# A change to a kernel

A Trainium2 kernel in Tile. Each change is traced through the code before it is run; then its result is given, and at the end why.

## The inputs

From the reference program:

~~~python
kernel_name = 'mk_cond_resid_d1_seqx_r2_6301cc'
_drawn_inputs = setup_inputs
def setup_inputs(seed: int=0):
    np.random.seed(seed)
    _w = jnp.asarray
    def _rec_inputs():
        import jax
        import jax.numpy as jnp
        _rk = jax.random.key(seed)
        x = -0.0002928 + 1 * jax.random.normal(jax.random.fold_in(_rk, 1), (8, 512, 512), jnp.float32)
        _lenS = 512 - jax.random.randint(jax.random.fold_in(_rk, 7), (8,), 0, max(1, 512 // 4) + 1, jnp.int32)
        _lenS2 = 512 - jax.random.randint(jax.random.fold_in(_rk, 8), (8,), 0, max(1, 512 // 4) + 1, jnp.int32)
        cond_1024 = 0.0061147 + 1.02565 * jax.random.normal(jax.random.fold_in(_rk, 11), (8, 512), jnp.float32)
        return (x, cond_1024)
    x, cond_1024 = _rec_inputs()
    def _L0_cond_setup():
        import jax, jax.numpy as jnp
        import numpy as np
        D_MODEL = 512
        NUM_HEADS = 16
        HEAD_DIM = D_MODEL // NUM_HEADS
        def _split_heads(t):
            B, S, _ = t.shape
            return t.reshape(B, S, NUM_HEADS, HEAD_DIM).transpose(0, 2, 1, 3)
        key = jax.random.key(seed)
        ks = jax.random.split(key, 8)
        B, S = (4, 512)
        scale = 1.0 / np.sqrt(D_MODEL)
        return {'x': jax.random.normal(ks[0], (B, S, D_MODEL), jnp.float32), 'tokens': jax.random.normal(ks[1], (B, 1, D_MODEL), jnp.float32), 'Wq': jax.random.normal(ks[2], (D_MODEL, D_MODEL), jnp.float32) * scale, 'bq': jnp.zeros((D_MODEL,), jnp.float32), 'Wk': jax.random.normal(ks[3], (D_MODEL, D_MODEL), jnp.float32) * scale, 'bk': jnp.zeros((D_MODEL,), jnp.float32), 'Wv': jax.random.normal(ks[4], (D_MODEL, D_MODEL), jnp.float32) * scale, 'bv': jnp.zeros((D_MODEL,), jnp.float32)}
    _L0_cond_all = _L0_cond_setup()
    _L0_cond_in = {k: v for k, v in _L0_cond_all.items() if k in ('Wq', 'bq', 'Wk', 'bk', 'Wv', 'bv')}
    del _L0_cond_all
    return {'x': x, 'cond_1024': cond_1024, 'L0_cond_Wq': _L0_cond_in['Wq'], 'L0_cond_bq': _L0_cond_in['bq'], 'L0_cond_Wk': _L0_cond_in['Wk'], 'L0_cond_bk': _L0_cond_in['bk'], 'L0_cond_Wv': _L0_cond_in['Wv'], 'L0_cond_bv': _L0_cond_in['bv']}
def setup_inputs(seed=0):
    import zlib
    import numpy as np
    out = dict(_drawn_inputs(seed))
    spreads = {'L0_cond_bq': (0.0, 0.38), 'L0_cond_bk': (0.0, 0.8), 'L0_cond_bv': (0.0, 0.1)}
    factors = {}
    for name, (base, spread) in spreads.items():
        noise = np.random.default_rng([zlib.crc32(name.encode()), seed]).standard_normal(out[name].shape)
        drawn = base * np.exp(spread * noise) if base else spread * noise
        out[name] = jnp.asarray(drawn.astype(out[name].dtype))
    for name, factor in factors.items():
        out[name] = (out[name] * factor).astype(out[name].dtype)
    return out
~~~

## The kernel

This version passes the check below.

~~~python
import math
from contextlib import ExitStack
import concourse.bass as bass
import concourse.tile as tile
from concourse import mybir
from concourse.masks import make_identity
from concourse._compat import with_exitstack
F32 = mybir.dt.float32
BF16 = mybir.dt.bfloat16
AF = mybir.ActivationFunctionType
ALU = mybir.AluOpType
AX = mybir.AxisListType
@with_exitstack
def kernel_body(
    ctx: ExitStack,
    tc: tile.TileContext,
    x: bass.AP,
    cond: bass.AP,
    Wq: bass.AP,
    bq: bass.AP,
    Wk: bass.AP,
    bk: bass.AP,
    Wv: bass.AP,
    bv: bass.AP,
    out: bass.AP,
):
    nc = tc.nc
    P = 128
    B, S, D = x.shape
    HD = 32
    H = D // HD
    G = D // P
    HG = P // HD
    NP = HG // 2
    NS = S // P
    NC = D // P
    SCALE = 1.0 / math.sqrt(HD)
    T = B * G
    HS = S // 2
    const = ctx.enter_context(tc.tile_pool(name="const", bufs=1))
    stage = ctx.enter_context(tc.tile_pool(name="stage", bufs=3))
    xp = ctx.enter_context(tc.tile_pool(name="xp", bufs=4))
    xtp = ctx.enter_context(tc.tile_pool(name="xtp", bufs=2))
    qkp = ctx.enter_context(tc.tile_pool(name="qkp", bufs=3))
    ep = ctx.enter_context(tc.tile_pool(name="ep", bufs=13))
    op = ctx.enter_context(tc.tile_pool(name="op", bufs=2))
    ring = ctx.enter_context(tc.tile_pool(name="ring", bufs=1, space=bass.MemoryType.PSUM))
    psum = ring.tile([P, 8, 512], F32, tag="psum", name="psum")
    TURNS = [
        (7, 2, 0, 1, 3, 4, 5, 6),
        (7, 0, 3, 4, 5, 6, 1, 2),
        (3, 0, 4, 5, 1, 2, 6, 7),
        (2, 5, 0, 1, 6, 7, 3, 4),
        (7, 0, 5, 6, 3, 4, 1, 2),
        (3, 0, 4, 5, 1, 2, 6, 7),
        (4, 5, 0, 1, 6, 7, 2, 3),
        (5, 0, 6, 7, 1, 2, 3, 4),
        (2, 5, 6, 7, 3, 4, 0, 1),
        (2, 5, 3, 4, 0, 1, 6, 7),
        (2, 5, 0, 1, 6, 7, 3, 4),
        (2, 5, 6, 7, 3, 4, 0, 1),
        (2, 5, 3, 4, 6, 7, 0, 1),
    ]
    turn = [0]
    def banks(i, n=1):
        j = TURNS[turn[0]][i]
        return psum[:, j, :] if n == 1 else psum[:, j : j + n, :]
    def advance():
        turn[0] = (turn[0] + 1) % 8 if turn[0] < 8 else turn[0] + 1
    count = [0]
    def one():
        count[0] += 1
        return psum[:, (count[0] - 1) % 8, :]
    xs = {}
    def load_x(n):
        if n < B * NS:
            xs[n] = xp.tile([P, D], F32, tag="x", name=f"x_{n}")
            nc.sync.dma_start(xs[n], x[n // NS, n % NS * P : (n % NS + 1) * P, :])
    xr = {}
    def load_residual(t):
        b, g = divmod(t, G)
        xr[t] = op.tile([P, NS, P], F32, tag="xr", name=f"xr_{t}", bufs=3)
        nc.sync.dma_start(
            xr[t], x[b].rearrange("(c p) d -> p c d", p=P)[:, :, g * P : (g + 1) * P]
        )
        bias = bvb[:, g * P : (g + 1) * P].unsqueeze(1).broadcast_to([P, NS, P])
        nc.gpsimd.tensor_tensor(xr[t], xr[t], bias, ALU.add)
    ws = {}
    for n in ("v", "q", "k"):
        ws[n] = stage.tile([P, NC, D], F32, tag="w", name=f"w_{n}")
    def load_w(n, w, queue):
        wv = w.rearrange("(c p) d -> p c d", p=P)
        for c in range(NC):
            queue.dma_start(ws[n][:, c, :], wv[:, c, :])
    cond_sb = const.tile([B, D], F32, tag="cond", name="cond_sb")
    nc.sync.dma_start(cond_sb, cond)
    for n in range(NS):
        load_x(n)
    load_w("q", Wq, nc.scalar)
    load_w("k", Wk, nc.sync)
    bqk = const.tile([P, 2, NC], F32, tag="bqk", name="bqk")
    nc.sync.dma_start(bqk[:, 0, :], bq.rearrange("(c p) -> p c", p=P))
    nc.sync.dma_start(bqk[:, 1, :], bk.rearrange("(c p) -> p c", p=P))
    bvb = const.tile([P, D], F32, tag="bvb", name="bvb")
    nc.sync.dma_start(bvb, bv.rearrange("(o d) -> o d", o=1).broadcast_to([P, D]))
    load_w("v", Wv, nc.sync)
    ident = const.tile([P, P], F32, tag="ident", name="ident")
    make_identity(nc, ident)
    identb = const.tile([P, P], BF16, tag="identb", name="identb")
    nc.vector.tensor_copy(identb, ident)
    ones = const.tile([P, P], F32, tag="ones", name="ones")
    nc.vector.memset(ones, 1.0)
    onesb = const.tile([P, P], BF16, tag="onesb", name="onesb")
    nc.vector.memset(onesb, 1.0)
    split = []
    for i in range(2):
        m = const.tile([P, NS, HG, HD], BF16, tag=f"split{i}", name=f"split{i}")
        nc.vector.memset(m, 0.0)
        split.append(m)
    condT = const.tile([P, NC, HD], F32, tag="condT", name="condT")
    nc.vector.memset(condT, 0.0)
    xc = const.tile([P, 4, 2, HS], F32, tag="xc", name="xc")
    vs = [const.tile([P, NS, D], F32, tag=f"v{i}", name=f"v{i}") for i in range(2)]
    wT = {
        n: const.tile([P, NC, D], F32, tag=f"wT{n}", name=f"wT_{n}") for n in ("q", "k", "v")
    }
    def transpose_w(n, dc, pt):
        for cc in range(NC):
            nc.tensor.transpose(
                pt[:, cc * P : (cc + 1) * P], ws[n][:, dc, cc * P : (cc + 1) * P], ident
            )
        o = wT[n][:, :, dc * P : (dc + 1) * P]
        pv = pt.rearrange("p (c s) -> p c s", c=NC)
        if n == "q":
            if dc % 2:
                nc.vector.tensor_scalar(o, pv, SCALE, None, ALU.mult)
            else:
                nc.scalar.activation(o, pv, AF.Copy, scale=SCALE)
        elif dc % 2:
            nc.vector.tensor_copy(o, pv)
        else:
            nc.scalar.copy(o, pv)
    wc = {}
    def combine_w(n):
        wc[n] = stage.tile([P, 4, 2, HS], F32, tag="w", name=f"wc_{n}")
        if n == "v":
            blk = wT[n].rearrange("p k (two f) -> p k two f", two=2)
            blk = [[blk[:, j * 2 : j * 2 + 2, i, :] for j in range(2)] for i in range(2)]
            to = [wc[n][:, i, :, :] for i in range(4)]
        else:
            blk = wT[n].rearrange("p k (u two f) -> p k u two f", u=2, two=2)
            blk = [[blk[:, j * 2 : j * 2 + 2, :, i, :] for j in range(2)] for i in range(2)]
            to = [wc[n][:, i, :, :].rearrange("p k (u f) -> p k u f", u=2) for i in range(4)]
        nc.gpsimd.tensor_tensor(to[0], blk[1][0], blk[1][1], ALU.add)
        nc.gpsimd.tensor_tensor(to[1], to[0], blk[0][0], ALU.subtract)
        nc.gpsimd.tensor_tensor(to[2], blk[0][0], blk[1][0], ALU.subtract)
        nc.gpsimd.tensor_tensor(to[3], blk[0][1], to[1], ALU.subtract)
    xT = {}
    def transpose_x(n, pt, leaves=nc.vector.tensor_copy):
        b, sc = divmod(n, NS)
        if b >= B:
            return
        if sc == 0:
            xT[b] = xtp.tile([P, NC, S], F32, tag="xT", name=f"xT_{b}")
        for cc in range(NC):
            nc.tensor.transpose(
                pt[:, cc * P : (cc + 1) * P], xs[n][:, cc * P : (cc + 1) * P], ident
            )
        leaves(xT[b][:, :, sc * P : (sc + 1) * P], pt.rearrange("p (c s) -> p c s", c=NC))
        load_x(n + NS)
    def combine_x(b, half):
        if b >= B:
            return
        blk = [[xT[b][:, i * 2 : i * 2 + 2, j * HS : (j + 1) * HS] for j in range(2)] for i in range(2)]
        to = [xc[:, i, :, :] for i in range(4)]
        if half == 0:
            nc.vector.tensor_tensor(to[2], blk[1][1], blk[0][1], ALU.subtract)
            nc.vector.tensor_tensor(to[1], to[2], blk[0][0], ALU.add)
        else:
            nc.vector.tensor_tensor(to[0], blk[0][1], blk[0][0], ALU.subtract)
            nc.vector.tensor_tensor(to[3], blk[1][0], to[1], ALU.subtract)
    qkT = {}
    pairs = {}
    def pair_of(t, n):
        if (n, t // 2) not in pairs:
            pairs[n, t // 2] = qkp.tile([P, 2, S], F32, tag=n, name=f"{n}T_{t // 2}")
        return pairs[n, t // 2]
    def project_qk_part(t, n, cc, pt):
        b, g = divmod(t, G)
        nc.tensor.matmul(
            pt,
            wT[n][:, cc, g * P : (g + 1) * P],
            xT[b][:, cc, :],
            start=(cc == 0),
            stop=(cc == NC - 1),
        )
    def project_qk_end(t, n, pt):
        b, g = divmod(t, G)
        o = pair_of(t, n)[:, t % 2, :]
        add = tok[:, "qk".index(n), g, b : b + 1]
        if n == "q":
            nc.vector.tensor_scalar(o, pt, add, None, ALU.add)
        else:
            nc.scalar.activation(o, pt, AF.Identity, bias=add)
        qkT[n, t] = o
    def project_qk(t, n, pt):
        for cc in range(NC):
            project_qk_part(t, n, cc, pt)
        project_qk_end(t, n, pt)
    def project_v(n, pt):
        b, sc = divmod(n, NS)
        for cc in range(NC):
            nc.tensor.matmul(
                pt,
                xT[b][:, cc, sc * P : (sc + 1) * P],
                wT["v"][:, cc, :],
                start=(cc == 0),
                stop=(cc == NC - 1),
            )
        nc.vector.tensor_copy(vs[b % 2][:, sc, :], pt)
    MADE_OF = [("11", "11"), ("12", "21"), (3, "22"), ("22", 3), (0, 0), (1, 1), (2, 2)]
    def block_of_w(n, i, u, kc):
        f = MADE_OF[i - 1][0]
        if n == "v":
            at = slice(0, HS) if f != "22" else slice(HS, D)
            if isinstance(f, int):
                return wc[n][:, f, kc, :]
        else:
            g = u * 2 + (f == "22")
            at = slice(g * P, (g + 1) * P)
            if isinstance(f, int):
                return wc[n][:, f, kc, u * P : (u + 1) * P]
        return wT[n][:, kc + 2 * (f != "11"), at]
    def block_of_x(b, i, kc, at):
        f = MADE_OF[i - 1][1]
        if isinstance(f, int):
            return xc[:, f, kc, at]
        off = HS * (f == "22")
        return xT[b][:, kc + 2 * (f != "11"), at.start + off : at.stop + off]
    def product(n, b, u, i, pt, kcs=(0, 1), cols=None):
        for kc in kcs:
            w = block_of_w(n, i, u, kc)
            if n == "v":
                xb = block_of_x(b, i, kc, slice(u * P, (u + 1) * P))
                nc.tensor.matmul(pt, xb, w, start=(kc == kcs[0]), stop=(kc == kcs[-1]))
            else:
                xb = block_of_x(b, i, kc, cols or slice(0, HS))
                nc.tensor.matmul(pt, w, xb, start=(kc == kcs[0]), stop=(kc == kcs[-1]))
    def twice(a):
        return a.unsqueeze(1).broadcast_to([P, 2, HS])
    def halves(a):
        return a.rearrange("p (h s) -> p h s", h=2)
    def parts_of(n, b, u):
        if n == "v":
            v = vs[b % 2]
            return v[:, u::2, :HS], v[:, u + 2, :HS], v[:, u::2, HS:], v[:, u + 2, HS:]
        o = pair_of(b * G + u * 2, n)
        return halves(o[:, 0, :]), o[:, 0, HS:], halves(o[:, 1, :]), o[:, 1, HS:]
    def plus(n, b, u, g, o, pt, rest):
        if n == "v":
            nc.vector.tensor_tensor(o, pt, rest, ALU.add)
        else:
            add = tok[:, "qk".index(n), u * 2 + g, b : b + 1]
            nc.vector.scalar_tensor_tensor(o, pt, add, rest, ALU.add, ALU.add)
    def first_products(n, b, u, dens, small, at):
        one_, two_ = banks(0), banks(at)
        c1, c12, c2, c22 = parts_of(n, b, u)
        m1 = c2[:, 0, :]
        product(n, b, u, 1, one_[:, :HS])
        nc.scalar.copy(m1, one_[:, :HS])
        dens()
        small()
        product(n, b, u, 6, two_[:, :HS])
        w = P if n == "k" else HS
        product(n, b, u, 2, two_[:, HS : HS + w], (0,), slice(0, w))
        product(n, b, u, 7, one_[:, HS:])
        nc.vector.tensor_tensor(c12, two_[:, :HS], m1, ALU.add)
        nc.vector.tensor_tensor(c1[:, 0, :w], two_[:, HS : HS + w], m1[:, :w], ALU.add)
        if w < HS:
            nc.gpsimd.tensor_copy(c1[:, 0, w:], m1[:, w:])
        plus(n, b, u, 1, c22, one_[:, HS:], c12)
    def other_products(n, b, u, dens, small, at):
        dens()
        one_, two_ = banks(at[0]), banks(at[1])
        product(n, b, u, 4, one_[:, :HS])
        product(n, b, u, 5, one_[:, HS:])
        small()
        if n == "k":
            product(n, b, u, 2, two_[:, :P], (1,), slice(0, P))
            product(n, b, u, 2, two_[:, P:HS], (1, 0), slice(P, HS))
        else:
            product(n, b, u, 2, two_[:, :HS], (1,))
        product(n, b, u, 3, two_[:, HS:])
        c1, c12, c2, c22 = parts_of(n, b, u)
        nc.vector.tensor_tensor(c12, one_[:, HS:], c12, ALU.add)
        nc.vector.tensor_tensor(c2, halves(one_), twice(c22), ALU.add)
        plus(n, b, u, 0, c1, halves(two_), c1)
        if n != "v":
            for g in range(2):
                qkT[n, b * G + u * 2 + g] = pair_of(b * G + u * 2, n)[:, g, :]
    def project_pair(n, b, r, dens, small, at):
        if b >= B:
            dens()
            small()
        else:
            (first_products, other_products)[r % 2](n, b, r // 2, dens, small, at)
    nmax = {}
    sums = {}
    def open_max(t):
        if t not in nmax:
            nmax[t] = op.tile([P, NS, HG, 1], F32, tag="nmax", name=f"nmax_{t}", bufs=3)
            sums[t] = op.tile([P, NS, HG, 1], F32, tag="sums", name=f"sums_{t}", bufs=3)
    def row_max(t, qc, prs=range(NP)):
        if t >= T:
            return
        open_max(t)
        for j in range(HG):
            row_scores(t, qc, j, banks(HG + j))
        for pr in prs:
            row_max_of(t, qc, pr, banks(HG + pr * 2, 2))
    def row_scores(t, qc, j, pt):
        r = slice(j * HD, (j + 1) * HD)
        nc.tensor.matmul(
            pt,
            qkT["q", t][r, qc * P : (qc + 1) * P],
            qkT["k", t][r, :],
            start=True,
            stop=True,
        )
    def row_max_of(t, qc, pr, pt):
        nc.vector.tensor_reduce(
            nmax[t][:, qc, pr * 2 : pr * 2 + 2, 0], pt, AX.X, ALU.max, negate=True
        )
    def row_max_pair(t, qc, pr, at=2):
        open_max(t)
        for i in range(2):
            row_scores(t, qc, pr * 2 + i, banks(at + i))
        row_max_of(t, qc, pr, banks(at, 2))
    def row_max_pairs(t, of, late=()):
        open_max(t)
        for k, (qc, pr) in enumerate(of):
            for i in range(2):
                row_scores(t, qc, pr * 2 + i, banks(HG + k * 2 + i))
        row_max_of(t, *of[0], banks(HG, 2))
        for f in late:
            f()
        row_max_of(t, *of[1], banks(HG + 2, 2))
    def denominators(t, qc, prs=range(NP)):
        if t >= T - 1:
            return
        for j in [pr * 2 + i for pr in prs for i in range(2)]:
            dead = op.tile([P, S], F32, tag="dead", name=f"dead_{t}_{qc}_{j}")
            nc.scalar.activation(
                dead,
                banks(HG + j),
                AF.Exp,
                bias=nmax[t][:, qc, j, :],
                accum_out=sums[t][:, qc, j, :],
            )
    def split_max(t):
        if t >= T:
            return
        m, sp = nmax[t], split[t % 2]
        rest = op.tile([P, NS, HG, 1], F32, tag="rest", name=f"rest_{t}")
        nc.gpsimd.tensor_copy(sp[:, :, :, 0:1], m)
        nc.gpsimd.tensor_tensor(rest, m, sp[:, :, :, 0:1], ALU.subtract)
        nc.gpsimd.tensor_copy(sp[:, :, :, 1:2], rest)
        nc.gpsimd.tensor_tensor(sp[:, :, :, 2:3], rest, sp[:, :, :, 1:2], ALU.subtract)
    maxT = {}
    def transpose_max(t, bank, copy=nc.vector.tensor_copy):
        if t >= T:
            return
        pt = bank.bitcast(BF16)
        for qc in range(NS):
            nc.tensor.transpose(
                pt[:, qc * P : (qc + 1) * P],
                split[t % 2][:, qc, :, :].rearrange("p h e -> p (h e)"),
                identb,
            )
        maxT[t] = op.tile([P, S], BF16, tag="maxT", name=f"maxT_{t}")
        copy(maxT[t], pt[:, :S])
    es = {}
    def exponentials(t, kc, at=None):
        bank = [psum[:, i, :] for i in at] if at else [banks(i) for i in range(HG)]
        for j in range(HG):
            r = slice(j * HD, j * HD + 3)
            nc.tensor.matmul(bank[j], onesb[r, :], maxT[t][r, :], start=True, stop=False)
        for j in range(HG):
            r = slice(j * HD, (j + 1) * HD)
            nc.tensor.matmul(
                bank[j],
                qkT["k", t][r, kc * P : (kc + 1) * P],
                qkT["q", t][r, :],
                start=False,
                stop=True,
            )
        for pr in range(NP):
            e = ep.tile([P, 2, S], F32, tag="e", name=f"e_{t}_{kc}_{pr}")
            es[t, kc, pr] = e
            if pr == 0 or at:
                for i in range(2):
                    nc.scalar.activation(e[:, i, :], bank[pr * 2 + i], AF.Exp)
            else:
                nc.scalar.activation(e, banks(2, 2), AF.Exp)
    def times_v(t, kc, pt, chunks=range(NS)):
        b, g = divmod(t, G)
        for j in range(HG):
            nc.tensor.matmul(
                pt[j * HD : (j + 1) * HD, :],
                vs[b % 2][:, kc, (g * HG + j) * HD : (g * HG + j + 1) * HD],
                es[t, kc, j // 2][:, j % 2, :],
                start=(kc == chunks[0]),
                stop=(kc == chunks[-1]),
            )
    def times_ones(of, pt, start):
        for j in range(HG):
            nc.tensor.matmul(
                pt[j * HD : (j + 1) * HD, :],
                ones[:, :HD],
                of[j // 2][:, j % 2, :],
                start=start,
                stop=not start,
            )
    oT = {}
    def leave(t, pt):
        oT[t] = op.tile([P, S], F32, tag="oT", name=f"oT_{t}")
        nc.vector.tensor_copy(oT[t], pt)
    def weighted(t, pt):
        for kc in range(NS):
            times_v(t, kc, pt)
        leave(t, pt)
    def untranspose(o, pt):
        for qc in range(NS):
            nc.tensor.transpose(
                pt[:, qc * P : (qc + 1) * P], o[:, qc * P : (qc + 1) * P], ident
            )
    res = {}
    recs = {}
    def invert(t, den):
        recs[t] = op.tile([P, NS, HG, 1], F32, tag="rec", name=f"rec_{t}")
        nc.vector.reciprocal(recs[t], den)
    def divide(t, pt):
        res[t] = op.tile([P, NS, P], F32, tag="res", name=f"res_{t}")
        nc.vector.tensor_tensor(
            res[t].rearrange("p c (h e) -> p c h e", h=HG),
            pt.rearrange("p (c h e) -> p c h e", c=NS, h=HG),
            recs[t].broadcast_to([P, NS, HG, HD]),
            ALU.mult,
        )
    def finish(t):
        b, g = divmod(t, G)
        y = res.pop(t)
        last = nc.vector if t == T - 2 else nc.gpsimd
        last.tensor_tensor(y, y, xr.pop(t), ALU.add)
        nc.sync.dma_start(
            out[b].rearrange("(c p) d -> p c d", p=P)[:, :, g * P : (g + 1) * P], y
        )
    tok = const.tile([P, 2, NC, B], F32, tag="tok", name="tok")
    part = {}
    def condition(n, pt):
        for cc in range(NC):
            nc.tensor.matmul(pt[cc * HD : (cc + 1) * HD, :], condT[:, cc, :], wT[n][:, cc, :])
        part[n] = const.tile([P, D], F32, tag=f"part{n}", name=f"part_{n}")
        nc.scalar.copy(part[n], pt)
    def condition_end(n, pt):
        i = "qk".index(n)
        untranspose(part[n], pt)
        sum4 = const.tile([P, NC, B], F32, tag=f"sum4{n}", name=f"sum4_{n}")
        nc.vector.tensor_reduce(
            sum4,
            pt.rearrange("p (d c e) -> p d e c", d=NC, c=NC)[:, :, 0:B, :],
            AX.X,
            ALU.add,
        )
        if n == "q":
            nc.vector.tensor_scalar(bqk[:, 0, :], bqk[:, 0, :], SCALE, None, ALU.mult)
        b1 = bqk[:, i, :].unsqueeze(2).broadcast_to([P, NC, B])
        nc.vector.tensor_tensor(sum4, sum4, b1, ALU.add)
        nc.vector.tensor_tensor(tok[:, i], sum4, b1, ALU.add)
    ctx.enter_context(
        tc.manual_schedule(
            engines={
                mybir.EngineType.PE,
                mybir.EngineType.Activation,
                mybir.EngineType.DVE,
                mybir.EngineType.Pool,
            }
        )
    )
    warm = one()
    for _ in range(28):
        nc.tensor.matmul(warm[:, :P], onesb, onesb, start=True, stop=True)
    for c in range(NS):
        transpose_x(c, one())
        transpose_w("q", c, one())
        if c == 1:
            pc = one()
            for cc in range(NC):
                nc.tensor.transpose(
                    pc[:, cc * B : (cc + 1) * B], cond_sb[:, cc * P : (cc + 1) * P], ident[:B, :B]
                )
            nc.vector.tensor_copy(
                condT[:, :, 0:B], pc[:, : NC * B].rearrange("p (c b) -> p c b", b=B)
            )
    pq = one()
    for cc in range(NC):
        project_qk_part(0, "q", cc, pq)
    condition("q", one())
    for c in range(NC):
        transpose_w("k", c, one())
    condition_end("q", one())
    project_qk_end(0, "q", pq)
    condition("k", one())
    pk = one()
    for cc in range(NC):
        project_qk_part(0, "k", cc, pk)
        if cc == 1:
            condition_end("k", one())
    project_qk_end(0, "k", pk)
    transpose_w("v", 0, one())
    transpose_w("v", 1, one())
    turn[0] = 3
    def nothing():
        pass
    def burst_of_maxima(t, qc):
        row_max(t, qc)
        if qc == NS - 1:
            split_max(t)
        denominators(t, qc)
    burst_of_maxima(0, 0)
    project_qk(1, "q", banks(1))
    advance()
    burst_of_maxima(0, 1)
    project_qk(1, "k", banks(1))
    advance()
    burst_of_maxima(0, 2)
    transpose_w("v", 2, banks(0))
    transpose_w("v", 3, banks(1))
    transpose_x(NS, banks(2))
    project_qk(2, "q", banks(3))
    advance()
    burst_of_maxima(0, 3)
    for n in ("v", "q", "k"):
        combine_w(n)
    transpose_x(NS + 1, banks(0))
    project_v(0, banks(3))
    transpose_x(NS + 2, banks(1))
    project_qk(2, "k", banks(2))
    advance()
    burst_of_maxima(1, 0)
    project_v(1, banks(3))
    transpose_max(0, banks(1))
    transpose_x(NS + 3, banks(2))
    project_qk(3, "q", banks(0))
    load_residual(0)
    advance()
    half1, half2 = range(NS // 2), range(NS // 2, NS)
    parts = {}
    def first_half(t, pt):
        for kc in half1:
            times_v(t, kc, pt, half1)
        if not parts:
            parts["all"] = stage.tile([P, NC, D], F32, tag="w", name="parts")
        parts[t] = parts["all"][:, t % NC, :]
        nc.vector.tensor_copy(parts[t], pt)
    def second_half(t, pt):
        for kc in half2:
            times_v(t, kc, pt, half2)
        oT[t] = op.tile([P, S], F32, tag="oT", name=f"oT_{t}")
        nc.vector.tensor_tensor(oT[t], pt, parts[t], ALU.add)
        invert(t, sums[t])
    def output(t, pt):
        untranspose(oT[t], pt)
        divide(t, pt)
        finish(t)
    for t in range(T - 3):
        b, r = divmod(t, G)
        exponentials(t, 0)
        row_max(t + 1, 1)
        qk_of = ((t - 1) // G + 1, (t - 1) % G)
        dens = lambda: denominators(t + 1, 1)
        if r % 2:
            turn_x = lambda: transpose_x(t + NS + 3, banks(1), nc.vector.tensor_copy)
            project_pair("q", *qk_of, dens, turn_x, 3)
        else:
            transpose_x(t + NS + 3, banks(0), nc.scalar.copy)
            if t:
                project_pair("q", *qk_of, dens, nothing, (1, 3))
            else:
                dens()
                project_qk(3, "k", banks(1))
        advance()
        exponentials(t, 1)
        row_max(t + 1, 2)
        denominators(t + 1, 2)
        if t:
            invert(t - 1, sums[t - 1])
            weighted(t - 1, banks(0))
        else:
            project_v(2, banks(0))
        if r < 2:
            combine_x(b + 1, r)
        advance()
        exponentials(t, 2)
        row_max(t + 1, 3)
        split_max(t + 1)
        dens = lambda: denominators(t + 1, 3)
        if r % 2:
            project_pair("k", *qk_of, dens, lambda: output(t - 1, banks(1)), 3)
        elif t:
            project_pair("k", *qk_of, dens, nothing, (0, 2))
        else:
            dens()
            project_v(3, banks(0))
        load_residual(t + 1)
        advance()
        exponentials(t, 3)
        row_max(t + 2, 0)
        if t == T - 4:
            transpose_max(t + 1, banks(0), nc.scalar.copy)
            denominators(t + 2, 0)
            output(t - 1, banks(1))
            first_half(t, banks(3))
            break
        dens = lambda: denominators(t + 2, 0)
        def small():
            transpose_max(t + 1, banks(1))
            if t and r % 2 == 0:
                output(t - 1, banks(2))
        project_pair("v", b + 1, r, dens, small, (0, 2) if r % 2 else 3)
        advance()
    t = T - 3
    turn[0] = 8
    exponentials(t, 0)
    row_max(t + 1, 1)
    denominators(t + 1, 1)
    second_half(t - 1, banks(0))
    row_max_pair(t + 2, 0, 0)
    advance()
    exponentials(t, 1)
    row_max(t + 1, 2)
    denominators(t + 1, 2)
    output(t - 1, banks(0))
    row_max_pair(t + 2, 0, 1)
    advance()
    exponentials(t, 2)
    row_max(t + 1, 3)
    split_max(t + 1)
    denominators(t + 1, 3)
    first_half(t, banks(0))
    row_max_pair(t + 2, 1, 0)
    load_residual(t + 1)
    advance()
    exponentials(t, 3)
    row_max_pairs(
        t + 2, [(1, 1), (2, 0)], [lambda: transpose_max(t + 1, banks(0))]
    )
    load_residual(t + 2)
    advance()
    t = T - 2
    pv, pd = banks(0), banks(1)
    exponentials(t, 0)
    row_max_pairs(t + 1, [(2, 1), (3, 0)])
    second_half(t - 1, pd)
    exponentials(t, 1, (3, 4, 6, 7))
    row_max_pair(t + 1, 3, 1, HG + 2)
    split_max(t + 1)
    times_v(t, 0, pv)
    output(t - 1, pd)
    exponentials(t, 2, (3, 4, 0, 1))
    times_v(t, 1, pv)
    transpose_max(t + 1, pd)
    exponentials(t, 3, (6, 7, 3, 4))
    times_v(t, 2, pv)
    exponentials(t + 1, 0, (0, 1, 6, 7))
    times_v(t, 3, pv)
    leave(t, pv)
    invert(t, sums[t])
    t += 1
    exponentials(t, 1, (3, 4, 0, 1))
    untranspose(oT[t - 1], pd)
    divide(t - 1, pd)
    times_v(t, 0, pv)
    acc2 = stage.tile([P, NC, D], F32, tag="w", name="acc")
    acc = [acc2[:, pr * 2 : pr * 2 + 2, :] for pr in range(NP)]
    for pr in range(NP):
        nc.vector.tensor_tensor(acc[pr], es[t, 0, pr], es[t, 1, pr], ALU.add)
    exponentials(t, 2, (6, 7, 3, 4))
    times_v(t, 1, pv)
    for pr in range(NP):
        nc.vector.tensor_tensor(acc[pr], acc[pr], es[t, 2, pr], ALU.add)
    finish(t - 1)
    exponentials(t, 3, (0, 1, 6, 7))
    times_v(t, 2, pv)
    times_ones(acc, pd, True)
    times_ones([es[t, 3, pr] for pr in range(NP)], pd, False)
    times_v(t, 3, pv)
    den = stage.tile([P, NC, D], F32, tag="w", name="den")[:, 0, :]
    nc.scalar.copy(den, pd)
    oT[t] = op.tile([P, S], F32, tag="oT", name=f"oT_{t}")
    two = [slice(0, HS), slice(HS, S)]
    nc.vector.tensor_copy(oT[t][:, two[0]], pv[:, two[0]])
    nc.scalar.copy(oT[t][:, two[1]], pv[:, two[1]])
    pi, po = psum[:, 3, :], [psum[:, 4, :], psum[:, 6, :]]
    untranspose(den, pi)
    recs[t] = op.tile([P, NS, HG, 1], F32, tag="rec", name=f"rec_{t}")
    nc.vector.reciprocal(
        recs[t], pi.rearrange("p (c h e) -> p c h e", c=NS, h=HG)[:, :, :, 0:1]
    )
    res[t] = op.tile([P, NS, P], F32, tag="res", name=f"res_{t}")
    b, g = divmod(t, G)
    for i in range(2):
        cs = slice(i * 2, i * 2 + 2)
        for qc in (i * 2, i * 2 + 1):
            nc.tensor.transpose(
                po[i][:, qc * P : (qc + 1) * P], oT[t][:, qc * P : (qc + 1) * P], ident
            )
        nc.vector.tensor_tensor(
            res[t][:, cs].rearrange("p c (h e) -> p c h e", h=HG),
            po[i][:, two[i]].rearrange("p (c h e) -> p c h e", c=2, h=HG),
            recs[t][:, cs].broadcast_to([P, 2, HG, HD]),
            ALU.mult,
        )
        last = (nc.gpsimd, nc.vector)[i]
        last.tensor_tensor(res[t][:, cs], res[t][:, cs], xr[t][:, cs], ALU.add)
        (nc.sync, nc.scalar)[i].dma_start(
            out[b].rearrange("(c p) d -> p c d", p=P)[:, cs, g * P : (g + 1) * P], res[t][:, cs]
        )
_INS = [
    "x", "cond_1024", "L0_cond_Wq", "L0_cond_bq", "L0_cond_Wk", "L0_cond_bk", "L0_cond_Wv",
    "L0_cond_bv",
]
_OUTS = [((8, 512, 512), "float32")]
def kernel(**inputs):
    import numpy as _np
    import concourse.bacc as _bacc
    import concourse.tile as _tile
    from concourse import mybir as _mybir
    from concourse.bass_utils import run_bass_kernel_spmd as _run
    nc = _bacc.Bacc("TRN2", target_bir_lowering=False, num_devices=1)
    arrays, args = {}, []
    for name in _INS:
        a = _np.ascontiguousarray(inputs[name])
        arrays[f"in_{name}_dram"] = a
        args.append(nc.dram_tensor(f"in_{name}_dram", a.shape, _mybir.dt.from_np(a.dtype), kind="ExternalInput").ap())
    for i, (shape, dtype) in enumerate(_OUTS):
        dt = _mybir.dt.from_np(_np.dtype(dtype))
        args.append(nc.dram_tensor(f"out_{i}_dram", shape, dt, kind="ExternalOutput").ap())
    with _tile.TileContext(nc) as tc:
        kernel_body(tc, *args)
    r = _run(nc, [arrays], core_ids=[0])
    got = tuple(r.results[0][f"out_{i}_dram"] for i in range(len(_OUTS)))
    return got[0]
~~~

## The check

Each version is built for the chip and then run in the instruction-level simulator with its race detector on. The run must end, and the outputs must be finite and agree with the reference within bounds. A version can fail by a data race, a semaphore race, a deadlock, NaN or inf, wrong values, a read of memory that it has not written, or a refusal by the build. The simulator fills memory that was never written with NaN and refuses most reads of bytes that still belong to an earlier tile. Tile gives a tile its slot at its first write; tiles of one tag take their slots in the order in which the code first writes them, while other ready work may be reordered; a deadlock over slots is found when the kernel is built. The race detector takes semaphore waits and drains, with what follows from them, as order. Queue order serves between TensorE's matmuls and transposes, except in the row-tile case below; on another engine it does not order a compute instruction's write after an earlier compute instruction's read, whatever the distance. It also counts as data races, when nothing orders them, two engines on one PSUM bank and 32-partition quadrant, reads included; two matmuls from different row tiles of one tiling mode into one bank and quadrant; and two Pool instructions in which different Q7 cores both read or both write the same 16 partitions, the cores being counted from each operand's start partition. A wait on an engine's compute instruction covers its earlier compute instructions. Most reads of SBUF or PSUM bytes last written under another tensor's name are refused, padding included.

## Change 1, to the kernel above

~~~diff
--- before.py
+++ after.py
@@ -556,16 +556,16 @@
     advance()
     half1, half2 = range(NS // 2), range(NS // 2, NS)
     parts = {}
-    def first_half(t, pt):
-        for kc in half1:
-            times_v(t, kc, pt, half1)
+    def first_half(t, pt, of=half1):
+        for kc in of:
+            times_v(t, kc, pt, of)
         if not parts:
             parts["all"] = stage.tile([P, NC, D], F32, tag="w", name="parts")
         parts[t] = parts["all"][:, t % NC, :]
         nc.vector.tensor_copy(parts[t], pt)
-    def second_half(t, pt):
-        for kc in half2:
-            times_v(t, kc, pt, half2)
+    def second_half(t, pt, of=half2):
+        for kc in of:
+            times_v(t, kc, pt, of)
         oT[t] = op.tile([P, S], F32, tag="oT", name=f"oT_{t}")
         nc.vector.tensor_tensor(oT[t], pt, parts[t], ALU.add)
         invert(t, sums[t])
@@ -631,23 +631,28 @@
         advance()
     t = T - 3
     turn[0] = 8
+    def keep_busy(n):
+        for _ in range(n):
+            nc.tensor.matmul(banks(1)[:, :P], onesb[:HD, :], onesb[:HD, :], start=True, stop=True)
     exponentials(t, 0)
     row_max(t + 1, 1)
     denominators(t + 1, 1)
     second_half(t - 1, banks(0))
     row_max_pair(t + 2, 0, 0)
+    keep_busy(6)
     advance()
     exponentials(t, 1)
     row_max(t + 1, 2)
     denominators(t + 1, 2)
     output(t - 1, banks(0))
     row_max_pair(t + 2, 0, 1)
+    keep_busy(16)
     advance()
     exponentials(t, 2)
     row_max(t + 1, 3)
     split_max(t + 1)
     denominators(t + 1, 3)
-    first_half(t, banks(0))
+    first_half(t, banks(0), range(NS - 1))
     row_max_pair(t + 2, 1, 0)
     load_residual(t + 1)
     advance()
@@ -661,7 +666,7 @@
     pv, pd = banks(0), banks(1)
     exponentials(t, 0)
     row_max_pairs(t + 1, [(2, 1), (3, 0)])
-    second_half(t - 1, pd)
+    second_half(t - 1, pd, [NS - 1])
     exponentials(t, 1, (3, 4, 6, 7))
     row_max_pair(t + 1, 3, 1, HG + 2)
     split_max(t + 1)
~~~

### Trace

1. The hunks, in order.
- Hunk 1: `first_half` and `second_half` gain a parameter `of`, with defaults `half1` = (0,1) and `half2` = (2,3). This touches the `times_v` chunk list and its start/stop flags.
- Hunk 2a: new `keep_busy(n)` issues n matmuls into `banks(1)[:, :P]`, with both operands `onesb[:HD, :]` (bf16, [32,128]).
- Hunk 2b: `keep_busy(6)` ends turn 8 and `keep_busy(16)` ends turn 9.
- Hunk 2c: in turn 10, `first_half(29, banks(0), range(3))` now reads `es[29,0..2]` and `vs[1][:, 0..2]`.
- Hunk 3: in turn 12, `second_half(29, pd, [3])` reads only `es[29,3]`.

2. Defaults. `half1, half2` are bound on the line above the definitions. T = 8·4 = 32. The calls `first_half(28, banks(3))` and `second_half(28, banks(0))` pass no `of`, so they emit what they did before.

3. Does the new split cover each key chunk once? In `times_v`, `start=(kc == chunks[0])` and `stop=(kc == chunks[-1])`. For `range(3)`: kc=0 starts, kc=1 has neither flag, kc=2 stops. For `[3]`: kc=3 both starts and stops. Head j writes `pt[j*32:(j+1)*32, :]`, its own quadrant, so the four groups in one bank do not clear each other's bits. `parts[29]` = `parts["all"][:, 1, :]` holds chunks 0–2, and `oT[29] = pt + parts[29]` adds chunk 3. The total is still all four chunks, summed in fp32 in another order.

4. Is `es[29,2]` written before its moved read? Turn 10 opens with `exponentials(t, 2)`, which creates `es[29,2,0]` and `es[29,2,1]` and writes them with `nc.scalar.activation`. `first_half` comes four lines later. These are pool tiles, so the ScalarE-to-TensorE wait is generated from the dataflow. On TensorE the score matmuls for those exponentials come earlier in program order, so the wait points backwards and forms no cycle. `vs[1][:, 2, :]` (b = 7) was finished by the v pairs for batch 7 at t = 24..27.

5. Slots of tag `e` (bufs=13). Before the change the last read of `es[29,2,*]` was in turn 12; now it is in turn 10. `es[29,3,*]` is still last read in turn 12. No lifetime grows, so slot pressure can only fall.

6. Banks in turn 10, `(2, 5, 0, 1, 6, 7, 3, 4)`. `banks(0)` is bank 2. `exponentials(29,2)` uses banks 2, 5, 0, 1, so bank 2 holds head 0's scores, which `activation(e[:, 0, :], bank[0], Exp)` reads before `first_half` rewrites it. The extra kc=2 matmuls go into the same group in bank 2, and `tensor_copy(parts[t], pt)` follows the last of them. `row_max_pair(31,1,0)` uses banks 0 and 1, and `row_max` uses 6, 7, 3, 4. No other writer of bank 2 lies inside the group.

7. Operands of `keep_busy`. lhsT is [K=32, M=128] and rhs is [32, 128], both bf16 from partition 0. The output is [128,128] fp32, 512 bytes inside one bank, starting at partition 0. `memset(onesb, 1.0)` wrote all of `onesb` at setup. The tile position is row 0 with K=32, matching the operands' start partition. Each result is 32.0, which is finite.

8. What does bank `banks(1)` hold in turn 8? The row is `(2, 5, 6, 7, 3, 4, 0, 1)`, so it is bank 5. `exponentials(29,0)` writes it for j=1 and `activation(e[:, 1, :], bank[1], Exp)` reads it. The other work uses different banks: `row_max` and `denominators` use 3, 4, 0, 1, `second_half(28)` uses 2, and `row_max_pair(31,0,0)` uses 6, 7. Bank 5 is dead after that activation. The filler is a write after that ScalarE read, in the one tile `psum`, where same-bank pairs of two engines are serialised. The read is earlier in program order and depends on no later TensorE work.

9. Turn 9, `(2, 5, 3, 4, 0, 1, 6, 7)`, gives bank 5 again. `output(28, banks(0))` uses 2, `row_max_pair(31,0,1)` uses 3 and 4, and `row_max(30,2)` uses 0, 1, 6, 7. The Trainium skill's page "PSUM — Partial Sum Buffer" states that `first_mm` clears bits only in the bank of the output, so no neighbouring group is disturbed. No group is open in bank 5 when the filler runs.

10. Does the filler leak into the next use of bank 5? In turns 9 and 10, `matmul(bank[j], onesb[r, :], maxT[t][r, :], start=True, stop=False)` with j=1 writes all 128 partitions and 512 columns with `start=True`. It overwrites the 32.0 values before the score matmul accumulates, so none of them survive.

11. Row tiles. That same page warns that two TensorE writes from different row tiles of one tiling mode into one bank and quadrant collide, and the check does not accept queue order for such a pair. The filler is row tile 0. Bank 5's other writers are j=1, with r starting at partition 32, which is row tile 1 of the 32-row mode. There are two pairs to test in each turn.
- Exponentials j=1, then filler: the activation of step 8 waits on the j=1 score matmul, and the filler waits on that activation. The semaphore chain orders this pair.
- Filler, then the next turn's j=1 opening matmul: no other engine reads bank 5 between them.

12. Is there any wait that closes the second pair? It would need a wait by TensorE, placed after the filler and at or before the j=1 matmul, that follows from completion of the filler. The filler is the last TensorE work before `advance()`. The next TensorE instructions are the j=0 opening matmul into bank 2 and then j=1 into bank 5. In turn 9, j=0 waits on the VectorE add `tensor_tensor(oT[t], pt, parts[t])` of `second_half(28)`, which waited on `times_v` matmuls issued before the filler. In turn 10, j=0 waits on `divide(28, pt)`, which waited on the `untranspose` matmuls, also before the filler. `maxT[29]` was written at t = 28. The j=1 matmul's cross-engine dependency is the activation already waited for. None of these follows from the filler.

13. A TensorE self-wait would close it, but Tile gives two TensorE instructions queue order only, and the remedy of separate PSUM tiles per row tile does not apply, since all eight banks are one tile `psum`. In the passing code a change of row tile on a bank comes after a ScalarE or VectorE read of it. For example, bank 6 goes from j=2 of `exponentials` through its activation to `row_scores` j=0. The filler has no reader, so that link is missing. The Trainium skill does not say how a K=3 operand maps to a tiling mode. The K=32 score matmul `qkT["k", t][r, ...]` at partition 32 writes bank 5 four instructions later with no covering wait either, and it shares K=32 and M=128 with the filler.

14. Weighing. The re-split of steps 3–6 is sound, and space and slots do not grow. The filler's values are harmless. The fault is the pair formed by the `keep_busy(6)` writes from row tile 0 and the j=1 writes of `exponentials(29, 1)` from row tile 1, into bank 5, columns 0–127, all quadrants, ordered by the queue alone. It recurs at the boundary of turns 9 and 10. It depends on missing waits and not on timing, so the forecast is a reported data race at the start of turn 9.

Verdict before the run: it fails with a data race (chance of passing: 17 in 100).

### Result

The version failed with a data race.

~~~text
PsumBankConflict: PSUM bank conflict (core 0): PE WRITE(psum_79) and the earlier PE WRITE(psum_79) both use PSUM bank 5, partitions 0-31, and nothing orders them: the earlier instruction is PE instruction #3642 and engine PE is only synchronized with PE instructions through #3628. PSUM collision: two Tensor Engine matmuls from different row tiles (stationary operands at SBUF partitions 0 and 32, tiling mode 32x128) write the same PSUM bank quadrant (partitions 0-127 and 0-127) without ordering. The PE array runs different row tiles of one tiling mode concurrently; on trn2 this is NRT error 1004 (PSUM_COLLISION) at 4 or more fp32 columns per matmul and silently wrong sums at 1-2 columns.
Prior Instruction I-6075 :  PE Matmult out=[dt.float32@psum_79_set+2560:[[4096, 128], [1, 128]]] in=[dt.bfloat16@onesb_119_set:[[128, 32], [1, 128]], dt.bfloat16@onesb_119_set:[[128, 32], [1, 128]]] start_tensor_calc=True stop_tensor_calc=True tile_size=(32, 128) tile_position=(0, 0) ldweights=False 
Current Instruction I-6077 :  PE Matmult out=[dt.float32@psum_79_set+2560:[[4096, 128], [1, 512]]] in=[dt.bfloat16@maxT_29_5998_set+16384:[[512, 3], [1, 512]], dt.bfloat16@onesb_119_set+4096:[[128, 3], [1, 128]]] start_tensor_calc=True stop_tensor_calc=False tile_size=(32, 128) tile_position=(32, 0) ldweights=False 
~~~

## Trying a fix

Steps 11 to 14 found it: I-6075 is the `keep_busy(6)` filler at row tile (0, 0), I-6077 the j=1 opening matmul at (32, 0), both in bank 5, with PE synchronized only through #3628, before #3642. The filler must use its neighbours' row tile.

~~~diff
--- before.py
+++ after.py
@@ -634,5 +634,7 @@
     def keep_busy(n):
         for _ in range(n):
-            nc.tensor.matmul(banks(1)[:, :P], onesb[:HD, :], onesb[:HD, :], start=True, stop=True)
+            nc.tensor.matmul(
+                banks(1)[:, :P], onesb[HD : 2 * HD, :], onesb[HD : 2 * HD, :], start=True, stop=True
+            )
     exponentials(t, 0)
     row_max(t + 1, 1)
~~~

Both fillers now start at partition 32. In turns 8 to 10 `banks(1)` is bank 5, written otherwise only by head j=1 from that row tile, so queue order serves before and after each filler. K, the output, the count and the value 32.0 stay, and `memset` covers those rows of `onesb`. The remaining risk is a fault in the re-split that the first report hid; steps 3 to 6 make that unlikely. Chance of passing: 94 in 100.

The patched version passed the check.

The run confirms that moving the filler to partition 32 clears the report at both turn boundaries; the patched version was not run on a chip. The patch cures the fault: filler and head j=1 now share a row tile. It gives up neither part of the change and adds no wait. The try's sentence that the filler "must" use its neighbours' row tile is stricter than the rule: a semaphore wait between the filler and the j=1 matmul that follows from the filler's completion would also order the pair. The message names no loop, so tying I-6075 to `keep_busy(6)` is an inference from the order of the boundaries. Nowhere else needs mending.

## Why change 1 failed

The rule is in the message and in the Trainium skill's page "PSUM — Partial Sum Buffer": different row tiles of one tiling mode may not write one bank and quadrant at once, and software must order them. Before the change, `activation(e[:, i, :], bank[pr * 2 + i], AF.Exp)` read the bank after each set of writes, and the next writer waited on it. On a chip (not run), an overlap at 128 columns raises error 1004, by both message and page.

The trace in hindsight. The forecast was right. Steps 11 to 13 decided it and hold: they compare the row tiles and find no wait that follows from the filler. Step 2 has a slip that changes nothing: `half1, half2` are bound two lines above the definitions, with `parts = {}` between. Step 13 left open how the K=3 operand maps to a tiling mode; the message settles it with `tile_size=(32, 128)` on I-6077, so the opening matmul is itself the colliding write. The patched version alters only the filler's operands, and it passed with the re-split of steps 3 to 6 in place.

To carry over. When a filler matmul with fewer than 128 contraction rows is added and nothing reads its output, compare its operands' start partition with those of the other matmuls into the same bank and quadrant, before it and after it. If the row tiles of a pair differ within one tiling mode, look for a semaphore wait between the two that follows from the completion of the earlier one, since queue order does not count.
